# A change to a kernel

A Trainium2 kernel in raw Bass. Each change is traced through the code before it is run; then its result is given, and at the end why.

## The inputs

The reference program's inputs, by name, type and shape:

~~~text
x: float32 [64, 256, 512]
ctx_768: float32 [64, 256, 384]
L0_xattn_W_text: float32 [512, 512]
L0_xattn_b_text: float32 [512]
L0_xattn_W_audio: float32 [384, 512]
L0_xattn_b_audio: float32 [512]
L0_xattn_W_out: float32 [512, 512]
L0_xattn_b_out: float32 [512]
L0_xattn_g1: float32 [512]
L0_xattn_beta1: float32 [512]
L0_xattn_g2: float32 [512]
L0_xattn_beta2: float32 [512]
L0_xattn_g_out: float32 [512]
L0_xattn_beta_out: float32 [512]
~~~

## The kernel

This version passes the check below. Parts that the changes do not touch are left out, as marked.

~~~python
from contextlib import ExitStack
import numpy as np
import concourse.bass as bass
from concourse import mybir
F32 = mybir.dt.float32
F32R = mybir.dt.float32r
ALU = mybir.AluOpType
ACT = mybir.ActivationFunctionType
AX_X = mybir.AxisListType.X
P = 128
EPS = 1e-5
def cross_attention_kernel(nc, x_rows, xT, c_rows, cT, w_text, b_text, w_audio, b_audio, w_out, b_out,
                           g1, beta1, g2, beta2, g_out, beta_out, out):
    N, T, D = x_rows.shape[0], x_rows.shape[2], x_rows.shape[3]
    DC = c_rows.shape[3]
    H = w_text.shape[1]
    NB = 2
    LT = ST = T // NB
    L = S = LT * P
    DT, CT, HT = D // P, DC // P, H // P
    assert D == H == 4 * P and LT == ST == 2 and T == HT == DT and NB * L == 512 and N >= 6 and N % 2 == 0
    SCALE = float(1.0 / np.sqrt(np.float32(H)))
    with ExitStack() as stack:
        def sb(name, shape, dt=F32):
            return stack.enter_context(nc.sbuf_tensor(name, shape, dt))
        def bank(name):
            return stack.enter_context(nc.psum_tensor(name, [P, 512], F32))
        def sem(name):
            return stack.enter_context(nc.semaphore(name))
# ... lines 30 to 35 left out
        wao_hi, wao_lo = sb("wao_hi", [P, CT, H], F32R), sb("wao_lo", [P, CT, H], F32R)
# ... lines 37 to 46 left out
        c_hi, c_lo = sb("c_hi", [P, T, DC], F32R), sb("c_lo", [P, T, DC], F32R)
        y_rows = [sb(f"y_rows{n}", [P, T, H]) for n in range(2)]
# ... lines 49 to 55 left out
        probs = sb("probs", [P, T, S])
        pT_hi, pT_lo = sb("pT_hi", [P, NB, ST * L], F32R), sb("pT_lo", [P, NB, ST * L], F32R)
        pcT_hi, pcT_lo = sb("pcT_hi", [P, CT, T * P], F32R), sb("pcT_lo", [P, CT, T * P], F32R)
        y_bn, y_mv = sb("y_bn", [P, T, 6]), sb("y_mv", [P, T, 2])
        y_sc = sb("y_sc", [P, T, 3])
        neg_max = sb("neg_max", [P, T])
        row_sum, row_inv = sb("row_sum", [P, T]), sb("row_inv", [P, T])
        ones = probs[:, 0, 0:P]
        last_rows = xT_in
        wide = [bank(f"wide{t}") for t in range(T)]
        turn = [bank(f"turn{n}") for n in range(2)]
        scores_both = stack.enter_context(nc.psum_tensor("scores_both", [P, NB * 512], F32))
        score = [scores_both[:, 512 * b:512 * (b + 1)] for b in range(NB)]
        wa_stage, wt_stage, wo_stage, waT_stage = k_cols, q_cols, y_rows[1], y_rows[0]
        wa_loaded, wo_loaded, wt_loaded = sem("wa_loaded"), sem("wo_loaded"), sem("wt_loaded")
        columns_loaded, rows_loaded = sem("columns_loaded"), sem("rows_loaded")
        x_loaded = [sem(f"x_loaded{n}") for n in range(2)]
        c_loaded = sem("c_loaded")
        xT_loaded, cT_loaded = sem("xT_loaded"), sem("cT_loaded")
        stored = [sem(f"stored{t}") for t in range(T)]
        passed = sem("passed")
        ident_zeroed, ident_made = sem("ident_zeroed"), sem("ident_made")
        wa_summed, wa_mean_made = sem("wa_summed"), sem("wa_mean_made")
# ... lines 79 to 86 left out
        k_done, q_done, out_done = sem("k_done"), sem("q_done"), sem("out_done")
        k_var, q_var, pT_done = sem("k_var"), sem("q_var"), sem("pT_done")
        score_done, pc_done = sem("score_done"), sem("pc_done")
# ... lines 90 to 96 left out
        probs_made, pT_hi_made, pc_hi_made = sem("probs_made"), sem("pT_hi_made"), sem("pc_hi_made")
        xT_split, cT_split, pT_split, pc_split = sem("xT_split"), sem("cT_split"), sem("pT_split"), sem("pc_split")
        k_added, k_summed, k_sq_hi, k_sq_lo = sem("k_added"), sem("k_summed"), sem("k_sq_hi"), sem("k_sq_lo")
        q_added, q_summed, q_sq_hi, q_sq_lo = sem("q_added"), sem("q_summed"), sem("q_sq_hi"), sem("q_sq_lo")
        k_normed, q_normed = sem("k_normed"), sem("q_normed")
        kT_split, qT_split = sem("kT_split"), sem("qT_split")
        y_summed, y_stats, y_moments = sem("y_summed"), sem("y_stats"), sem("y_moments")
        q_scaled, neg_max_made, sums_inverted = sem("q_scaled"), sem("neg_max_made"), sem("sums_inverted")
        k_paired, q_paired = sem("k_paired"), sem("q_paired")
        y_var, y_rstd = sem("y_var"), sem("y_rstd")
        y_scales = sem("y_scales")
        c_hi_made, c_split, x_biased = sem("c_hi_made"), sem("c_split"), sem("x_biased")
        y_scaled, y_ready = sem("y_scaled"), sem("y_ready")
        x_last, last_biased = sem("x_last"), sem("last_biased")
        tail_log, tail_rstd, tail_scales = sem("tail_log"), sem("tail_rstd"), sem("tail_scales")
        tail_normed, tail_scaled, pool_ready = sem("tail_normed"), sem("tail_scaled"), sem("pool_ready")
        rows_gained, rows_ready = sem("rows_gained"), sem("rows_ready")
        def wait(eng, semaphore, value):
            if not isinstance(value, int) or value > 0:
                eng.wait_ge(semaphore, value)
        def wait_apart(eng, semaphore, value):
            if not isinstance(value, int) or value > 0:
                eng.wait_ge(semaphore, value)
                eng.sem_inc(passed, 1)
        def run_steps(eng, step):
            step(0, 0, first=True)
            step(1, 1)
            with eng.Fori(2, N - 2, 2) as i:
                step(i, 0)
                step(i + 1, 1)
            step(N - 2, 0)
            step(N - 1, 1, last=True)
        block = stack.enter_context(nc.Block())
        @block.sync
        def _(sp):
            def load_cT(i):
                sp.dma_start(cT_in[:], cT[i]).then_inc(cT_loaded, 16)
            def load_xT(i):
                sp.dma_start(xT_in[:], xT[i]).then_inc(xT_loaded, 16)
            def load_c(i):
                sp.dma_start(c_kept[:], c_rows[i]).then_inc(c_loaded, 16)
            def load_x(i, odd, t):
                sp.dma_start(y_rows[odd][:, t, :], x_rows[i, :, t, :]).then_inc(x_loaded[odd], 16)
            sp.dma_start(wa_stage[:, 0:CT, :], w_audio.rearrange("(t p) h -> p t h", p=P)).then_inc(wa_loaded, 16)
            load_cT(0)
            columns = [(ba_col, b_audio), (bt_col, b_text), (g1_col, g1), (beta1_col, beta1),
                       (g2_col, g2), (beta2_col, beta2)]
            rows = [(bao_row, b_out), (go_row, g_out), (betao_row, beta_out)]
            for to, of in columns:
                sp.dma_start(to[:], of.rearrange("(t p) -> p t", p=P),
                             allow_slow_non_contiguous=True).then_inc(columns_loaded, 16)
            sp.dma_start(wt_stage[:], w_text.rearrange("(t p) h -> p t h", p=P)).then_inc(wt_loaded, 16)
            load_xT(0)
            sp.dma_start(wo_stage[:], w_out.rearrange("(t p) h -> p t h", p=P)).then_inc(wo_loaded, 16)
            for to, of in rows:
                sp.dma_start(to[:], of.partition_broadcast(P)).then_inc(rows_loaded, 16)
            def store_y(j, odd, t):
                wait_apart(sp, y_ready, T * j + t + 1)
                sp.dma_start(out[j, :, t, :], y_rows[odd][:, t, :]).then_inc(stored[t], 16)
            load_c(0)
            def step(i, odd, first=False, last=False):
                if not last:
                    wait_apart(sp, cT_split, CT * (i + 1))
                    load_cT(i + 1)
                    if first:
                        sp.wait_ge(x0_split, DT)
                    else:
                        wait_apart(sp, xT_split, 16 * i)
                    load_xT(i + 1)
                if last:
                    sp.wait_ge(xT_split, 16 * (N - 1))
                    sp.dma_start(last_rows[:], x_rows[N - 1]).then_inc(x_last, 16)
                if first:
                    sp.wait_ge(wao_done, CT)
                elif isinstance(i, int) and i == 1:
                    sp.wait_ge(bao_done, 1)
                else:
                    for t in range(T):
                        store_y(i - 2, odd, t)
                for t in range(0 if last else T):
                    if not isinstance(i, int) or i >= 2:
                        wait_apart(sp, stored[t], 16 * (i - 1))
                    load_x(i, odd, t)
                if not last:
                    wait_apart(sp, c_split, T * (i + 1))
                    load_c(i + 1)
            run_steps(sp, step)
            for n, t in enumerate((0, 1)):
                sp.wait_ge(pool_ready, n + 1)
                sp.dma_start(out[N - 2, :, t, :], y_rows[0][:, t, :]).then_inc(stored[t], 16)
            for n, t in enumerate((2, 3)):
                sp.wait_ge(rows_ready, n + 1)
                sp.dma_start(out[N - 2, :, t, :], y_rows[0][:, t, :]).then_inc(stored[t], 16)
            for ready, count, t in ((pool_ready, 3, 0), (rows_ready, 3, 2), (pool_ready, 4, 1), (rows_ready, 4, 3)):
                sp.wait_ge(ready, count)
                sp.dma_start(out[N - 1, :, t, :], last_rows[:, t, :]).then_inc(stored[t], 16)
            for t in range(T):
                sp.wait_ge(stored[t], 16 * N)
        @block.tensor
        def _(pe):
            def product(to, terms, ready=None, count=0, also_ready=None):
                n = len(terms)
                for m, (a_hi, a_lo, b_hi, b_lo) in enumerate(terms):
                    if ready is not None:
                        pe.wait_ge(ready, count + m + 1)
                    if also_ready is not None:
                        pe.wait_ge(also_ready, m + 1)
                    nc.tensor.matmul(to, a_hi, b_hi, start=(m == 0), stop=False)
                    nc.tensor.matmul(to, a_hi, b_lo, start=False, stop=False)
                    done = nc.tensor.matmul(to, a_lo, b_hi, start=False, stop=(m == n - 1))
                return done
            def transposes(to, blocks):
                for m, b in enumerate(blocks):
                    done = nc.tensor.transpose(to[:, m * P:(m + 1) * P], b, ident[:])
                return done
            def project_k(i, h):
                if isinstance(i, int) and i == 0:
                    pe.wait_ge(waT_copied, h + 1)
                wait(pe, y_summed, T * (i - 2) + h + 1)
                cols = slice(h * P, (h + 1) * P)
                terms = [(wa_hi[:, d, cols], wa_lo[:, d, cols], cT_hi[:, d, :], cT_lo[:, d, :]) for d in range(CT)]
                at_begin = isinstance(i, int) and i == 0 and h == 0
                product(wide[h][:], terms, cT_split if h == 0 else None, CT * i,
                        wa_split if at_begin else None).then_inc(k_done, 1)
            def project_q(i, h, part=None):
# ... lines 222 to 234 left out
                if part != 0:
                    done.then_inc(q_done, 1)
            def mean_squares(i, to, sq_hi_made, sq_lo_made, var):
                pe.wait_ge(sq_hi_made, i + 1)
                nc.tensor.matmul(to, mean_of[:], sq_hi[:], start=True, stop=False)
                pe.wait_ge(sq_lo_made, i + 1)
                nc.tensor.matmul(to, mean_of[:], sq_lo[:], start=False, stop=True).then_inc(var, 1)
            def scores(i, b, l):
                at = LT * b + l
                rows, keys = slice(at * P, (at + 1) * P), slice(b * S, (b + 1) * S)
                done = product(score[b][:, l * S:(l + 1) * S],
                               [(qT_hi[:, h, rows], qT_lo[:, h, rows], kT_hi[:, h, keys], kT_lo[:, h, keys])
                                for h in range(HT)], qT_split if at == 0 else None, HT * i)
                if l == LT - 1:
                    done.then_inc(score_done, 1)
            def turned(of, b, s):
                return of[:, b, :].rearrange("p (l s c) -> p s l c", l=LT, s=ST)[:, s]
            def probs_context(j, d, batches=range(NB)):
                if d == 0:
                    pe.wait_ge(c_split, T * (j + 1))
                to = (score[0], score[1], turn[0])[d]
                cols = slice(d * P, (d + 1) * P)
                for b in batches:
                    if d == 0:
                        pe.wait_ge(pT_split, NB * j + b + 1)
                    done = product(to[:, b * L:(b + 1) * L],
                                   [(c_hi[:, ST * b + s, cols], c_lo[:, ST * b + s, cols],
                                     turned(pT_hi, b, s), turned(pT_lo, b, s))
                                    for s in range(ST)])
                if batches[-1] == NB - 1:
                    done.then_inc(pc_done, 1)
            def output_part(j, t, d):
                pe.wait_ge(pc_split, CT * j + d + 1)
                rows = slice(t * P, (t + 1) * P)
                hi, lo = pcT_hi[:, d, rows], pcT_lo[:, d, rows]
                nc.tensor.matmul(wide[t][:], hi, wao_hi[:, d, :], start=(d == 0), stop=False)
                nc.tensor.matmul(wide[t][:], hi, wao_lo[:, d, :], start=False, stop=False)
                done = nc.tensor.matmul(wide[t][:], lo, wao_hi[:, d, :], start=False, stop=(d == CT - 1))
                if d == CT - 1:
                    done.then_inc(out_done, 1)
            def output(j, t):
                for d in range(CT):
                    output_part(j, t, d)
            def fold_weights(d):
                if d == 0:
                    pe.wait_ge(waT_copied, HT)
                    pe.wait_ge(wo_loaded, 16)
                pe.wait_ge(q_centred, d + 1)
                for h in range(HT):
                    done = nc.tensor.matmul(wide[d][:], waT_stage[:, h, d * P:(d + 1) * P], wo_stage[:, h, :],
                                            start=(h == 0), stop=(h == HT - 1))
                done.then_inc(wao_done, 1)
            def fold_bias():
                pe.wait_ge(q_centred, HT)
                for h in range(HT):
                    done = nc.tensor.matmul(wide[CT][:], ba_col[:, h:h + 1].broadcast_to([P, P]), wo_stage[:, h, :],
                                            start=(h == 0), stop=(h == HT - 1))
                done.then_inc(bao_done, 1)
            pe.wait_ge(ident_made, 3)
            pe.wait_ge(wa_loaded, 16)
# ... lines 295 to 334 left out
                    fold_bias()
                pe.wait_ge(kT_split, HT * (i + 1))
                scores(i, 0, 0)
                scores(i, 0, 1)
                scores(i, 1, 0)
                scores(i, 1, 1)
                if first:
                    pe.wait_ge(wao_split, CT)
                    pe.wait_ge(bao_made, 1)
            run_steps(pe, step)
            pe.wait_ge(q_centred, HT * N)
            output(N - 2, T - 1)
            for b, d in ((0, 0), (0, 2), (0, 1), (1, 0), (1, 1), (1, 2)):
                if (b, d) == (0, 2):
                    pe.wait_ge(c_split, T * N)
                if (b, d) == (0, 1):
                    pe.wait_ge(pT_split, NB * N)
                probs_context(N - 1, d, range(b, b + 1))
            for t in range(T):
                output(N - 1, t)
        @block.scalar
        def _(act):
            def xT_high(i):
                act.wait_ge(xT_loaded, 16 * (i + 1))
                wait(act, q_done, T * i)
                nc.scalar.copy(xT_hi[:], xT_in[:]).then_inc(xT_hi_made, 1)
            def xT_minus(i):
                act.wait_ge(xT_hi_made, i + 1)
                nc.scalar.mul(xT_lo[:], xT_hi[:].bitcast(F32), -1.0).then_inc(xT_negated, 1)
            def c_high(i):
                act.wait_ge(c_loaded, 16 * (i + 1))
                wait(act, pc_done, CT * i)
                nc.scalar.copy(c_hi[:], c_kept[:]).then_inc(c_hi_made, 1)
            def cT_high(i, d):
                act.wait_ge(cT_loaded, 16 * (i + 1))
                wait(act, k_done, T * i)
                nc.scalar.copy(cT_hi[:, d, :], cT_in[:, d, :]).then_inc(cT_hi_made, 1)
            def pT_high(j, b):
                act.wait_ge(pT_done, j + 1)
                wait(act, pc_done, CT * j)
                nc.scalar.copy(pT_hi[:, b, :], score[b][:]).then_inc(pT_hi_made, 1)
            def pc_high(j, d):
                act.wait_ge(pc_done, CT * j + d + 1)
                wait(act, out_done, T * j)
                of = (score[0], score[1], turn[0])[d]
                nc.scalar.copy(pcT_hi[:, d, :], of[:]).then_inc(pc_hi_made, 1)
            def centre(to, h, bias, done, i, centred, squared):
                act.wait_ge(done, HT * i + h + 1)
                nc.scalar.activation(squares[:, h, :], wide[h][:], ACT.Square, bias=bias[:, h:h + 1]).then_inc(squared, 1)
                nc.scalar.activation(to[:, h, :], wide[h][:], ACT.Identity, bias=bias[:, h:h + 1]).then_inc(centred, 1)
            def k_centre(i, h):
                wait(act, kT_split, HT * (i - 1) + h + 1)
                wait(act, q_sq_lo if h == 3 else q_summed, i)
                centre(k_cols, h, bac_col, k_done, i, k_centred, k_squared)
            def q_centre(i, h):
                wait(act, qT_split, HT * (i - 1) + h + 1)
                act.wait_ge(k_sq_lo if h == 3 else k_summed, i + 1)
                centre(q_cols, h, btc_col, q_done, i, q_centred, q_squared)
            def rstd_of(i, of, var, log, rstd):
                act.wait_ge(var, i + 1)
                nc.scalar.activation(of[:], of[:], ACT.Ln, bias=eps[:]).then_inc(log, 1)
                act.wait_ge(log, i + 1)
                nc.scalar.activation(of[:], of[:], ACT.Exp, scale=-0.5).then_inc(rstd, 1)
            def k_high(i, h):
                act.wait_ge(k_normed, HT * i + h + 1)
                nc.scalar.activation(kT_hi[:, h, :], k_cols[:, h, :], ACT.Identity,
                                     bias=beta2_col[:, h:h + 1]).then_inc(kT_hi_made, 1)
            def q_high(i, h):
                act.wait_ge(q_normed, HT * i + h + 1)
                nc.scalar.activation(qT_hi[:, h, :], q_cols[:, h, :], ACT.Identity,
                                     bias=beta1_col[:, h:h + 1]).then_inc(qT_hi_made, 1)
            def y_norm(j, odd, t):
                act.wait_ge(y_scales, T * j + t + 1)
                nc.scalar.activation(y_rows[odd][:, t, :], y_rows[odd][:, t, :], ACT.Identity,
                                     scale=y_sc[:, t, 0:1], bias=y_sc[:, t, 1:2]).then_inc(y_normed, 1)
            def exponentials(i, b):
                act.wait_ge(neg_max_made, NB * i + b + 1)
                wait(act, pT_done, i)
                wait(act, sums_inverted, i)
                for l in range(LT):
                    at = LT * b + l
                    nc.scalar.activation(probs[:, at, :], score[b][:, l * S:(l + 1) * S], ACT.Exp,
                                         bias=neg_max[:, at:at + 1],
                                         accum_out=row_sum[:, at:at + 1]).then_inc(probs_made, 1)
            def wao_high(d):
                act.wait_ge(wao_done, d + 1)
                nc.scalar.copy(wao_hi[:, d, :], wide[d][:]).then_inc(wao_hi_made, 1)
            def wa_high():
                act.wait_ge(wa_mean_made, 1)
                for d in range(CT):
                    if d > 0:
                        cT_high(0, d)
                    nc.scalar.activation(wa_hi[:, d, :], wa_stage[:, d, :], ACT.Identity,
                                         bias=wa_mean[:, d:d + 1]).then_inc(wa_hi_made, 1)
            def waT_copy(h):
                act.wait_ge(waT_done, h + 1)
                nc.scalar.copy(waT_stage[:, h, 0:DC], wide[h][:, 0:DC]).then_inc(waT_copied, 1)
# ... lines 432 to 443 left out
            def step(i, odd, first=False, last=False):
# ... lines 445 to 499 left out
                exponentials(i, 0)
            def rstd_tail(at, t, n):
                j = N - 2 + at // T
                act.wait_ge(y_moments, T * j + t + n)
                nc.scalar.activation(y_sc[:, t:t + n, 2:3], y_mv[:, t:t + n, 1:2], ACT.Ln,
                                     bias=eps[:]).then_inc(tail_log, n)
                act.wait_ge(tail_log, at + n)
                nc.scalar.activation(y_sc[:, t:t + n, 0:1], y_sc[:, t:t + n, 2:3], ACT.Exp,
                                     scale=-0.5).then_inc(tail_rstd, n)
            def norm_tail(rows, t, count):
                act.wait_ge(tail_scales, count)
                nc.scalar.activation(rows[:, t, :], rows[:, t, :], ACT.Identity, scale=y_sc[:, t, 0:1],
                                     bias=y_sc[:, t, 1:2]).then_inc(tail_normed, 1)
            run_steps(act, step)
            rstd_tail(0, 0, 2)
            exponentials(N - 1, 1)
            for b in range(NB):
                pT_high(N - 1, b)
            norm_tail(y_rows[0], 0, 1)
            norm_tail(y_rows[0], 1, 2)
            rstd_tail(2, 2, 2)
            for d in range(CT):
                pc_high(N - 1, d)
            for t in range(T):
                rstd_tail(T + t, t, 1)
                if t < 2:
                    norm_tail(last_rows, t, t + 3)
        @block.vector
        def _(dve):
            def low(to, whole, hi):
                return nc.vector.tensor_tensor(to, whole, hi.bitcast(F32), ALU.subtract)
            def x0_low(d):
                dve.wait_ge(xT_hi_made, 1)
                low(xT_lo[:, d, :], xT_in[:, d, :], xT_hi[:, d, :]).then_inc(x0_split, 1)
            def cT_low(i, d):
                dve.wait_ge(cT_hi_made, CT * i + d + 1)
                low(cT_lo[:, d, :], cT_in[:, d, :], cT_hi[:, d, :]).then_inc(cT_split, 1)
            def turn_p(j, quadrants):
                dve.wait_ge(probs_made, T * (j + 1))
                Q = 32
                of = probs[:].rearrange("p t s -> p (t s)").rearrange("p (k c) -> p k c", c=P)
                to = scores_both[:].rearrange("p (k c) -> p k c", c=P)
                for a in quadrants:
                    for b in range(P // Q):
                        done = nc.vector.transpose(to[Q * b:Q * (b + 1), :, Q * a:Q * (a + 1)],
                                                   of[Q * a:Q * (a + 1), :, Q * b:Q * (b + 1)])
                if a == P // Q - 1:
                    done.then_inc(pT_done, 1)
            def pT_low(j, b):
                dve.wait_ge(pT_hi_made, NB * j + b + 1)
                low(pT_lo[:, b, :], score[b][:], pT_hi[:, b, :]).then_inc(pT_split, 1)
            def pc_low(j, d):
                dve.wait_ge(pc_hi_made, CT * j + d + 1)
                of = (score[0], score[1], turn[0])[d]
                low(pcT_lo[:, d, :], of[:], pcT_hi[:, d, :]).then_inc(pc_split, 1)
            def add_square(i, paired, squared, added):
                dve.wait_ge(paired, i + 1)
                dve.wait_ge(squared, HT * i + 3)
                nc.vector.tensor_tensor(squares[:, 2, :], squares[:, 0, :], squares[:, 2, :],
                                        ALU.add).then_inc(added, 1)
            def sum_squares(i, squared, added, summed):
                dve.wait_ge(added, i + 1)
                dve.wait_ge(squared, HT * (i + 1))
                nc.vector.tensor_tensor(squares[:, 3, :], squares[:, 2, :], squares[:, 3, :],
                                        ALU.add).then_inc(summed, 1)
            def split_sum(i, var_before, before, summed, hi_made, lo_made):
                wait(dve, var_before, before)
                dve.wait_ge(summed, i + 1)
                nc.vector.tensor_copy(sq_hi[:], squares[:, 3, :]).then_inc(hi_made, 1)
                dve.wait_ge(hi_made, i + 1)
                low(sq_lo[:], squares[:, 3, :], sq_hi[:]).then_inc(lo_made, 1)
            def norm(i, h, rs, cols, gain, centred, spread, normed):
                if h == 0:
                    dve.wait_ge(spread, i + 1)
                dve.wait_ge(centred, HT * i + h + 1)
                nc.vector.scalar_tensor_tensor(out=cols[:, h, :], in0=cols[:, h, :], scalar=gain[:, h:h + 1],
                                               in1=rs[:], op0=ALU.mult, op1=ALU.mult).then_inc(normed, 1)
            def shifted_low(i, h, lo, hi, cols, shift, hi_made, split):
                dve.wait_ge(hi_made, HT * i + h + 1)
                nc.vector.scalar_tensor_tensor(out=lo[:, h, :], in0=cols[:, h, :], scalar=shift[:, h:h + 1],
                                               in1=hi[:, h, :].bitcast(F32), op0=ALU.add,
                                               op1=ALU.subtract).then_inc(split, 1)
            def k_norm(i, h):
                norm(i, h, turn[0], k_cols, g2_col, k_centred, k_rstd, k_normed)
            def q_norm(i, h):
                norm(i, h, turn[1], q_cols, g1_col, q_centred, q_rstd, q_normed)
            def k_low(i, h):
                shifted_low(i, h, kT_lo, kT_hi, k_cols, beta2_col, kT_hi_made, kT_split)
            def q_low(i, h):
                shifted_low(i, h, qT_lo, qT_hi, q_cols, beta1_col, qT_hi_made, qT_split)
            def y_sum(j, odd, t):
                dve.wait_ge(out_done, T * j + t + 1)
                dve.wait_ge(x_biased, 16 * (j + 1))
                dve.wait_ge(sums_inverted, j + 1)
                rows = y_rows[odd][:, t, :]
                nc.vector.scalar_tensor_tensor(out=rows, in0=wide[t][:], scalar=row_inv[:, t:t + 1],
                                               in1=rows, op0=ALU.mult, op1=ALU.add).then_inc(y_summed, 1)
            def y_stat(j, odd, t):
                dve.wait_ge(y_summed, T * j + t + 1)
                nc.vector.bn_stats(y_bn[:, t, :], y_rows[odd][:, t, :]).then_inc(y_stats, 1)
            def y_moment(j, t):
                wait_apart(dve, y_stats, T * j + t + 1)
                nc.vector.bn_aggr(y_mv[:, t, :], y_bn[:, t, :]).then_inc(y_moments, 1)
            def maxima(i, b):
                tiles = slice(LT * b, LT * (b + 1))
                dve.wait_ge(score_done, NB * i + b + 1)
                nc.vector.reduce_max(neg_max[:, tiles], score[b][:].rearrange("p (l s) -> p l s", l=LT),
                                     AX_X, negate=True).then_inc(neg_max_made, 1)
            def invert_sums(j):
                dve.wait_ge(probs_made, T * (j + 1))
                nc.vector.reciprocal(row_inv[:], row_sum[:]).then_inc(sums_inverted, 1)
            def last_sum(t):
                dve.wait_ge(out_done, T * (N - 1) + t + 1)
                dve.wait_ge(last_biased, 16)
                dve.wait_ge(sums_inverted, N)
                rows = last_rows[:, t, :]
                nc.vector.scalar_tensor_tensor(out=rows, in0=wide[t][:], scalar=row_inv[:, t:t + 1],
                                               in1=rows, op0=ALU.mult, op1=ALU.add).then_inc(y_summed, 1)
                dve.wait_ge(y_summed, T * (N - 1) + t + 1)
                nc.vector.bn_stats(y_bn[:, t, :], rows).then_inc(y_stats, 1)
            def gain_rows(rows, j, t):
                dve.wait_ge(y_moments, T * j + t + 1)
                nc.vector.scalar_tensor_tensor(out=rows[:, t, :], in0=rows[:, t, :], scalar=y_mv[:, t, 0:1],
                                               in1=go_row[:], op0=ALU.subtract, op1=ALU.mult).then_inc(rows_gained, 1)
            def shift_rows(rows, at, t, n):
                dve.wait_ge(tail_rstd, at)
                dve.wait_ge(rows_gained, n)
                nc.vector.scalar_tensor_tensor(out=rows[:, t, :], in0=rows[:, t, :], scalar=y_sc[:, t, 0:1],
                                               in1=betao_row[:], op0=ALU.mult, op1=ALU.add).then_inc(rows_ready, 1)
            def weights_means(of, n, mean, summed, mean_made):
                nc.vector.reduce_sum(mean[:], of[:, 0:n, :], AX_X).then_inc(summed, 1)
                dve.wait_ge(summed, 1)
                nc.vector.tensor_scalar(mean[:], mean[:], -1.0 / H, None, ALU.mult).then_inc(mean_made, 1)
            def weights_low(to_lo, to_hi, of, d, mean, hi_made, split):
                dve.wait_ge(hi_made, d + 1)
                nc.vector.scalar_tensor_tensor(out=to_lo[:, d, :], in0=of[:, d, :], scalar=mean[:, d:d + 1],
                                               in1=to_hi[:, d, :].bitcast(F32), op0=ALU.add,
                                               op1=ALU.subtract).then_inc(split, 1)
            def wao_low(d):
                dve.wait_ge(wao_hi_made, d + 1)
                low(wao_lo[:, d, :], wide[d][:], wao_hi[:, d, :]).then_inc(wao_split, 1)
            def make_bao():
                dve.wait_ge(bao_done, 1)
                dve.wait_ge(rows_loaded, 16 * 3)
                nc.vector.tensor_tensor(bao_row[:], wide[CT][:], bao_row[:], ALU.add).then_inc(bao_made, 1)
            dve.wait_ge(wa_loaded, 16)
            weights_means(wa_stage, CT, wa_mean, wa_summed, wa_mean_made)
# ... lines 647 to 652 left out
            dve.wait_ge(b_summed, 1)
            nc.vector.tensor_scalar(b_mean[:], b_sum[:], -1.0 / H, None, ALU.mult).then_inc(b_mean_made, 1)
            dve.wait_ge(b_mean_made, 1)
            for n, (to, of) in enumerate(((bac_col, ba_col), (btc_col, bt_col))):
                nc.vector.tensor_scalar(to[:], of[:], b_mean[:, n:n + 1], None, ALU.add).then_inc(b_centred, 1)
            for of in (g1_col, beta1_col):
                nc.vector.tensor_scalar(of[:], of[:], SCALE, None, ALU.mult).then_inc(q_scaled, 1)
            dve.wait_ge(wt_loaded, 16)
            weights_means(wt_stage, DT, wt_mean, wt_summed, wt_mean_made)
            def step(i, odd, first=False, last=False):
# ... lines 663 to 709 left out
                if not last:
                    cT_low(i + 1, 0)
                    cT_low(i + 1, 1)
                if not first:
                    y_sum(j, 1 - odd, 0)
                    y_sum(j, 1 - odd, 1)
                if not last:
                    cT_low(i + 1, 2)
                maxima(i, 0)
                if not first:
                    y_sum(j, 1 - odd, 2)
                if last:
                    for t in (0, 1):
                        y_stat(j, 1 - odd, t)
                        y_moment(j, t)
                maxima(i, 1)
                if not first and not last:
                    y_sum(j, 1 - odd, 3)
                if not first and not last:
                    for t in range(T):
                        y_stat(j, 1 - odd, t)
                    for t in range(T):
                        y_moment(j, t)
            run_steps(dve, step)
            y_stat(N - 2, 0, 2)
            y_moment(N - 2, 2)
            turn_p(N - 1, range(4))
            pT_low(N - 1, 0)
            y_sum(N - 2, 0, 3)
            pT_low(N - 1, 1)
            dve.wait_ge(y_summed, T * (N - 1))
            invert_sums(N - 1)
            y_stat(N - 2, 0, 3)
            y_moment(N - 2, 3)
            gain_rows(y_rows[0], N - 2, 2)
            pc_low(N - 1, 0)
            pc_low(N - 1, 1)
            pc_low(N - 1, 2)
            gain_rows(y_rows[0], N - 2, 3)
            shift_rows(y_rows[0], 4, 2, 1)
            last_sum(0)
            dve.wait_ge(tail_scales, 2)
            y_moment(N - 1, 0)
            last_sum(1)
            y_moment(N - 1, 1)
            shift_rows(y_rows[0], 4, 3, 2)
            last_sum(2)
            y_moment(N - 1, 2)
            gain_rows(last_rows, N - 1, 2)
            shift_rows(last_rows, T + 3, 2, 3)
            last_sum(3)
            y_moment(N - 1, 3)
            gain_rows(last_rows, N - 1, 3)
            shift_rows(last_rows, T + 4, 3, 4)
        @block.gpsimd
        def _(pool):
            def scales(j, t):
                at = T * j + t + 2
                both = slice(t, t + 2)
                wait_apart(pool, y_moments, at)
                nc.gpsimd.tensor_scalar(y_sc[:, both, 2:3], y_mv[:, both, 1:2], EPS, 1.0, ALU.add,
                                        ALU.mult).then_inc(y_var, 2)
                pool.wait_ge(y_var, at)
                nc.gpsimd.tensor_tensor(y_sc[:, both, 0:1], y_sc[:, both, 2:3], neg_half[:, 0:2].rearrange("p (t o) -> p t o", o=1),
                                        ALU.pow).then_inc(y_rstd, 2)
                wait_apart(pool, y_rstd, at)
                for n in (t, t + 1):
                    nc.gpsimd.tensor_scalar(y_sc[:, n, 1:2], y_mv[:, n, 0:1], y_sc[:, n, 0:1], neg_one[:, 0:1],
                                            ALU.mult, ALU.mult).then_inc(y_scales, 1)
            def pair_squares(i, squared, paired):
                pool.wait_ge(squared, HT * i + 2)
                nc.gpsimd.tensor_tensor(squares[:, 0, :], squares[:, 0, :], squares[:, 1, :],
                                        ALU.add).then_inc(paired, 1)
            def add_xT(i):
                wait_apart(pool, xT_negated, i)
                nc.gpsimd.dma_start(xT_lo[:], xT_in[:], accum_op=ALU.add).then_inc(xT_split, 16)
            def split_c(i, t):
                if t == 0:
                    pool.wait_ge(c_hi_made, i + 1)
                nc.gpsimd.tensor_tensor(c_lo[:, t, :], c_kept[:, t, :], c_hi[:, t, :].bitcast(F32),
                                        ALU.subtract).then_inc(c_split, 1)
            def bias_x(i, odd):
                wait_apart(pool, x_loaded[odd], 8 * T * (i - odd) + 16 * T)
                wait_apart(pool, x_biased, 16 * i)
                nc.gpsimd.dma_start(y_rows[odd][:], bao_row[:].rearrange("p (o h) -> p o h", o=1).broadcast_to([P, T, H]),
                                    accum_op=ALU.add).then_inc(x_biased, 16)
            def finish_y(j, odd, t):
                rows = y_rows[odd][:, t, :]
                pool.wait_ge(y_normed, T * j + t + 1)
                nc.gpsimd.tensor_tensor(rows, rows, go_row[:], ALU.mult).then_inc(y_scaled, 1)
                pool.wait_ge(y_scaled, T * j + t + 1)
                nc.gpsimd.tensor_tensor(rows, rows, betao_row[:], ALU.add).then_inc(y_ready, 1)
            def bias_last():
                pool.wait_ge(x_last, 16)
                nc.gpsimd.dma_start(last_rows[:], bao_row[:].rearrange("p (o h) -> p o h", o=1).broadcast_to([P, T, H]),
                                    accum_op=ALU.add).then_inc(last_biased, 16)
            def tail_scale(t, count):
                pool.wait_ge(tail_rstd, count)
                nc.gpsimd.tensor_scalar(y_sc[:, t, 1:2], y_mv[:, t, 0:1], y_sc[:, t, 0:1], neg_one[:, 0:1],
                                        ALU.mult, ALU.mult).then_inc(tail_scales, 1)
            def gain_tail(of, t, n):
                pool.wait_ge(tail_normed, n)
                nc.gpsimd.tensor_tensor(of[:, t, :], of[:, t, :], go_row[:], ALU.mult).then_inc(tail_scaled, 1)
            def shift_tail(of, t, n):
                pool.wait_ge(tail_scaled, n)
                nc.gpsimd.tensor_tensor(of[:, t, :], of[:, t, :], betao_row[:], ALU.add).then_inc(pool_ready, 1)
# ... lines 816 to 863 left out
_INS = ["L0_xattn_W_text", "L0_xattn_b_text", "L0_xattn_W_audio", "L0_xattn_b_audio",
        "L0_xattn_W_out", "L0_xattn_b_out", "L0_xattn_g1", "L0_xattn_beta1", "L0_xattn_g2", "L0_xattn_beta2",
        "L0_xattn_g_out", "L0_xattn_beta_out"]
def kernel(**inputs):
# ... lines 868 to 873 left out
    B, L, D = x.shape
    DC = ctx.shape[2]
    N, TOK = B // 2, 2 * L
    T = TOK // P
    def rows(a):
        return a.reshape(N, T, P, a.shape[2]).transpose(0, 2, 1, 3)
    def columns(a):
        return a.reshape(N, TOK, a.shape[2] // P, P).transpose(0, 3, 2, 1)
# ... lines 882 to 884 left out
    for name, of in laid_out + [(name, inputs[name]) for name in _INS]:
        a = _np.ascontiguousarray(of)
        arrays[f"in_{name}"] = a
        args.append(nc.dram_tensor(f"in_{name}", a.shape, _mybir.dt.from_np(a.dtype), kind="ExternalInput").ap())
    out = nc.dram_tensor("out", arrays["in_x_rows"].shape, _mybir.dt.float32, kind="ExternalOutput").ap()
# ... lines 890 to 894 left out
~~~

## The check

Each version is built for the chip and then run in the instruction-level simulator with its race detector on. The run must end, and the outputs must be finite and agree with the reference within bounds. A version can fail by a data race, a semaphore race, a deadlock, NaN or inf, wrong values, a read of memory that it has not written, or a refusal by the build. The simulator fills memory that was never written with NaN and refuses most reads of bytes that still belong to an earlier tile.

## Change 1, to the kernel above

~~~diff
--- before.py
+++ after.py
@@ -107,10 +107,12 @@
         y_scales = sem("y_scales")
         c_hi_made, c_split, x_biased = sem("c_hi_made"), sem("c_split"), sem("x_biased")
         y_scaled, y_ready = sem("y_scaled"), sem("y_ready")
+        last_pT_done, last_pT_hi_made, last_pT_split = sem("last_pT_done"), sem("last_pT_hi_made"), sem("last_pT_split")
         x_last, last_biased = sem("x_last"), sem("last_biased")
         tail_log, tail_rstd, tail_scales = sem("tail_log"), sem("tail_rstd"), sem("tail_scales")
         tail_normed, tail_scaled, pool_ready = sem("tail_normed"), sem("tail_scaled"), sem("pool_ready")
         rows_gained, rows_ready = sem("rows_gained"), sem("rows_ready")
+        last_pc_done, last_pc_hi, last_pc_split = sem("last_pc_done"), sem("last_pc_hi"), sem("last_pc_split")
         def wait(eng, semaphore, value):
             if not isinstance(value, int) or value > 0:
                 eng.wait_ge(semaphore, value)
@@ -181,11 +183,8 @@
                     wait_apart(sp, c_split, T * (i + 1))
                     load_c(i + 1)
             run_steps(sp, step)
-            for n, t in enumerate((0, 1)):
-                sp.wait_ge(pool_ready, n + 1)
-                sp.dma_start(out[N - 2, :, t, :], y_rows[0][:, t, :]).then_inc(stored[t], 16)
-            for n, t in enumerate((2, 3)):
-                sp.wait_ge(rows_ready, n + 1)
+            for ready, count, t in ((rows_ready, 1, 2), (pool_ready, 1, 0), (rows_ready, 2, 3), (pool_ready, 2, 1)):
+                sp.wait_ge(ready, count)
                 sp.dma_start(out[N - 2, :, t, :], y_rows[0][:, t, :]).then_inc(stored[t], 16)
             for ready, count, t in ((pool_ready, 3, 0), (rows_ready, 3, 2), (pool_ready, 4, 1), (rows_ready, 4, 3)):
                 sp.wait_ge(ready, count)
@@ -249,6 +248,10 @@
                     done.then_inc(score_done, 1)
             def turned(of, b, s):
                 return of[:, b, :].rearrange("p (l s c) -> p s l c", l=LT, s=ST)[:, s]
+            def turn_last_p(b):
+                pe.wait_ge(probs_made, T * (N - 1) + LT * (b + 1))
+                transposes(score[b], [probs[:, LT * b + l, s * P:(s + 1) * P] for l in range(LT)
+                                      for s in range(ST)]).then_inc(last_pT_done, 1)
             def probs_context(j, d, batches=range(NB)):
                 if d == 0:
                     pe.wait_ge(c_split, T * (j + 1))
@@ -341,17 +344,40 @@
                 if first:
                     pe.wait_ge(wao_split, CT)
                     pe.wait_ge(bao_made, 1)
+            def last_context(b, d):
+                to = (turn[0], turn[1], score[0])[d]
+                cols = slice(d * P, (d + 1) * P)
+                product(to[:, b * L:(b + 1) * L],
+                        [(c_hi[:, ST * b + s, cols], c_lo[:, ST * b + s, cols],
+                          turned(pT_hi, b, s), turned(pT_lo, b, s))
+                         for s in range(ST)]).then_inc(last_pc_done, 1)
+            def last_output(t):
+                rows = slice(t * P, (t + 1) * P)
+                for d in range(CT):
+                    pe.wait_ge(last_pc_split, CT * (t // LT) + d + 1)
+                    hi, lo = pcT_hi[:, d, rows], pcT_lo[:, d, rows]
+                    nc.tensor.matmul(wide[t][:], hi, wao_hi[:, d, :], start=(d == 0), stop=False)
+                    nc.tensor.matmul(wide[t][:], hi, wao_lo[:, d, :], start=False, stop=False)
+                    done = nc.tensor.matmul(wide[t][:], lo, wao_hi[:, d, :], start=False, stop=(d == CT - 1))
+                done.then_inc(out_done, 1)
             run_steps(pe, step)
+            turn_last_p(0)
             pe.wait_ge(q_centred, HT * N)
             output(N - 2, T - 1)
-            for b, d in ((0, 0), (0, 2), (0, 1), (1, 0), (1, 1), (1, 2)):
-                if (b, d) == (0, 2):
-                    pe.wait_ge(c_split, T * N)
-                if (b, d) == (0, 1):
-                    pe.wait_ge(pT_split, NB * N)
-                probs_context(N - 1, d, range(b, b + 1))
-            for t in range(T):
-                output(N - 1, t)
+            turn_last_p(1)
+            pe.wait_ge(c_split, T * N)
+            pe.wait_ge(q_normed, HT * N)
+            for b in range(NB):
+                pe.wait_ge(last_pT_split, b + 1)
+                for d in range(CT):
+                    last_context(b, d)
+            pe.wait_ge(y_summed, T * (N - 2) + 2)
+            last_output(0)
+            last_output(1)
+            pe.wait_ge(rows_ready, 1)
+            last_output(2)
+            pe.wait_ge(rows_ready, 2)
+            last_output(3)
         @block.scalar
         def _(act):
             def xT_high(i):
@@ -373,6 +399,9 @@
                 act.wait_ge(pT_done, j + 1)
                 wait(act, pc_done, CT * j)
                 nc.scalar.copy(pT_hi[:, b, :], score[b][:]).then_inc(pT_hi_made, 1)
+            def last_pT_high(b):
+                act.wait_ge(last_pT_done, b + 1)
+                nc.scalar.copy(pT_hi[:, b, :], score[b][:]).then_inc(last_pT_hi_made, 1)
             def pc_high(j, d):
                 act.wait_ge(pc_done, CT * j + d + 1)
                 wait(act, out_done, T * j)
@@ -510,16 +539,26 @@
                 act.wait_ge(tail_scales, count)
                 nc.scalar.activation(rows[:, t, :], rows[:, t, :], ACT.Identity, scale=y_sc[:, t, 0:1],
                                      bias=y_sc[:, t, 1:2]).then_inc(tail_normed, 1)
+            def last_pc_high(b, d):
+                if (b, d) == (0, 0):
+                    act.wait_ge(out_done, T * (N - 1))
+                act.wait_ge(last_pc_done, CT * b + d + 1)
+                of, cols = (turn[0], turn[1], score[0])[d], slice(b * L, (b + 1) * L)
+                nc.scalar.copy(pcT_hi[:, d, cols], of[:, cols]).then_inc(last_pc_hi, 1)
             run_steps(act, step)
+            act.wait_ge(pc_done, CT * (N - 1))
+            last_pT_high(0)
+            exponentials(N - 1, 1)
             rstd_tail(0, 0, 2)
-            exponentials(N - 1, 1)
-            for b in range(NB):
-                pT_high(N - 1, b)
+            last_pT_high(1)
+            rstd_tail(2, 2, 1)
+            for d in range(CT):
+                last_pc_high(0, d)
             norm_tail(y_rows[0], 0, 1)
+            for d in range(CT):
+                last_pc_high(1, d)
             norm_tail(y_rows[0], 1, 2)
-            rstd_tail(2, 2, 2)
-            for d in range(CT):
-                pc_high(N - 1, d)
+            rstd_tail(3, 3, 1)
             for t in range(T):
                 rstd_tail(T + t, t, 1)
                 if t < 2:
@@ -548,6 +587,9 @@
             def pT_low(j, b):
                 dve.wait_ge(pT_hi_made, NB * j + b + 1)
                 low(pT_lo[:, b, :], score[b][:], pT_hi[:, b, :]).then_inc(pT_split, 1)
+            def last_pT_low(b):
+                dve.wait_ge(last_pT_hi_made, b + 1)
+                low(pT_lo[:, b, :], score[b][:], pT_hi[:, b, :]).then_inc(last_pT_split, 1)
             def pc_low(j, d):
                 dve.wait_ge(pc_hi_made, CT * j + d + 1)
                 of = (score[0], score[1], turn[0])[d]
@@ -608,24 +650,35 @@
             def invert_sums(j):
                 dve.wait_ge(probs_made, T * (j + 1))
                 nc.vector.reciprocal(row_inv[:], row_sum[:]).then_inc(sums_inverted, 1)
+            def wide_sum(rows, j, t):
+                dve.wait_ge(out_done, T * j + t + 1)
+                dve.wait_ge(sums_inverted, j + 1)
+                nc.vector.scalar_tensor_tensor(out=wide[t][:], in0=wide[t][:], scalar=row_inv[:, t:t + 1],
+                                               in1=rows[:, t, :], op0=ALU.mult, op1=ALU.add).then_inc(y_summed, 1)
+            def wide_stat(j, t):
+                dve.wait_ge(y_summed, T * j + t + 1)
+                nc.vector.bn_stats(y_bn[:, t, :], wide[t][:]).then_inc(y_stats, 1)
             def last_sum(t):
                 dve.wait_ge(out_done, T * (N - 1) + t + 1)
-                dve.wait_ge(last_biased, 16)
                 dve.wait_ge(sums_inverted, N)
                 rows = last_rows[:, t, :]
                 nc.vector.scalar_tensor_tensor(out=rows, in0=wide[t][:], scalar=row_inv[:, t:t + 1],
                                                in1=rows, op0=ALU.mult, op1=ALU.add).then_inc(y_summed, 1)
                 dve.wait_ge(y_summed, T * (N - 1) + t + 1)
                 nc.vector.bn_stats(y_bn[:, t, :], rows).then_inc(y_stats, 1)
-            def gain_rows(rows, j, t):
+            def gain_wide(j, t):
                 dve.wait_ge(y_moments, T * j + t + 1)
-                nc.vector.scalar_tensor_tensor(out=rows[:, t, :], in0=rows[:, t, :], scalar=y_mv[:, t, 0:1],
+                nc.vector.scalar_tensor_tensor(out=wide[t][:], in0=wide[t][:], scalar=y_mv[:, t, 0:1],
                                                in1=go_row[:], op0=ALU.subtract, op1=ALU.mult).then_inc(rows_gained, 1)
-            def shift_rows(rows, at, t, n):
+            def shift_wide(rows, at, t, n):
                 dve.wait_ge(tail_rstd, at)
                 dve.wait_ge(rows_gained, n)
-                nc.vector.scalar_tensor_tensor(out=rows[:, t, :], in0=rows[:, t, :], scalar=y_sc[:, t, 0:1],
+                nc.vector.scalar_tensor_tensor(out=rows[:, t, :], in0=wide[t][:], scalar=y_sc[:, t, 0:1],
                                                in1=betao_row[:], op0=ALU.mult, op1=ALU.add).then_inc(rows_ready, 1)
+            def last_pc_low(b, d):
+                dve.wait_ge(last_pc_hi, CT * b + d + 1)
+                of, cols = (turn[0], turn[1], score[0])[d], slice(b * L, (b + 1) * L)
+                low(pcT_lo[:, d, cols], of[:, cols], pcT_hi[:, d, cols]).then_inc(last_pc_split, 1)
             def weights_means(of, n, mean, summed, mean_made):
                 nc.vector.reduce_sum(mean[:], of[:, 0:n, :], AX_X).then_inc(summed, 1)
                 dve.wait_ge(summed, 1)
@@ -716,12 +769,13 @@
                 if not last:
                     cT_low(i + 1, 2)
                 maxima(i, 0)
-                if not first:
-                    y_sum(j, 1 - odd, 2)
                 if last:
+                    wide_sum(y_rows[1 - odd], j, 2)
                     for t in (0, 1):
                         y_stat(j, 1 - odd, t)
                         y_moment(j, t)
+                elif not first:
+                    y_sum(j, 1 - odd, 2)
                 maxima(i, 1)
                 if not first and not last:
                     y_sum(j, 1 - odd, 3)
@@ -731,36 +785,39 @@
                     for t in range(T):
                         y_moment(j, t)
             run_steps(dve, step)
-            y_stat(N - 2, 0, 2)
+            last_pT_low(0)
+            wide_stat(N - 2, 2)
             y_moment(N - 2, 2)
-            turn_p(N - 1, range(4))
-            pT_low(N - 1, 0)
-            y_sum(N - 2, 0, 3)
-            pT_low(N - 1, 1)
+            gain_wide(N - 2, 2)
+            last_pT_low(1)
+            wide_sum(y_rows[0], N - 2, 3)
+            shift_wide(y_rows[0], 3, 2, 1)
+            for d in range(CT):
+                last_pc_low(0, d)
+            wide_stat(N - 2, 3)
+            for d in range(CT):
+                last_pc_low(1, d)
+            y_moment(N - 2, 3)
+            gain_wide(N - 2, 3)
             dve.wait_ge(y_summed, T * (N - 1))
             invert_sums(N - 1)
-            y_stat(N - 2, 0, 3)
-            y_moment(N - 2, 3)
-            gain_rows(y_rows[0], N - 2, 2)
-            pc_low(N - 1, 0)
-            pc_low(N - 1, 1)
-            pc_low(N - 1, 2)
-            gain_rows(y_rows[0], N - 2, 3)
-            shift_rows(y_rows[0], 4, 2, 1)
+            shift_wide(y_rows[0], 4, 3, 2)
+            dve.wait_ge(last_biased, 16)
             last_sum(0)
             dve.wait_ge(tail_scales, 2)
             y_moment(N - 1, 0)
             last_sum(1)
             y_moment(N - 1, 1)
-            shift_rows(y_rows[0], 4, 3, 2)
-            last_sum(2)
+            wide_sum(last_rows, N - 1, 2)
+            wide_stat(N - 1, 2)
             y_moment(N - 1, 2)
-            gain_rows(last_rows, N - 1, 2)
-            shift_rows(last_rows, T + 3, 2, 3)
-            last_sum(3)
+            gain_wide(N - 1, 2)
+            wide_sum(last_rows, N - 1, 3)
+            wide_stat(N - 1, 3)
             y_moment(N - 1, 3)
-            gain_rows(last_rows, N - 1, 3)
-            shift_rows(last_rows, T + 4, 3, 4)
+            shift_wide(last_rows, T + 3, 2, 3)
+            gain_wide(N - 1, 3)
+            shift_wide(last_rows, T + 4, 3, 4)
         @block.gpsimd
         def _(pool):
             def scales(j, t):
~~~

### Trace

**Step 1. Hunks in order.**
- Semaphores: adds `last_pT_done`, `last_pT_hi_made`, `last_pT_split`, `last_pc_done`, `last_pc_hi`, `last_pc_split`.
- SP tail: the stores of `out[N-2]` are reordered to tiles 2, 0, 3, 1 on `rows_ready` and `pool_ready`.
- PE `turn_last_p(b)`: four fp32 transposes of `probs` into `score[b]`.
- PE `last_context(b, d)`: writes columns `b*L:(b+1)*L` of `(turn[0], turn[1], score[0])[d]`. `last_output(t)` writes `wide[t]`. The PE tail is new.
- ACT: `last_pT_high` reads `score[b]`, and `last_pc_high(b, d)` reads half of the bank for d. The tail is reordered and `rstd_tail(2,2,2)` is split in two.
- DVE: adds `last_pT_low`, `wide_sum`, `wide_stat`, `gain_wide`, `shift_wide` (working in `wide[t]`) and `last_pc_low`. The `last_biased` wait is hoisted. The last step and the tail are new.

**Step 2. Constants.** P=128, T=HT=4, LT=ST=NB=2, L=S=256, and CT=3 from the three-element bank tuples. `kernel`, `project_q` and the `step` bodies are partly left out and are not relied on.

**Step 3. `turn_last_p`: is `score[b]` overwritten before its readers finish?** b=0 waits `probs_made >= 4(N-1)+2` and b=1 waits for 4N. These are the Exp activations that read `score[b]`, and they follow `neg_max_made`, so `maxima` is done as well. Block m = 2l+s lands at columns 128m, which matches `"p (l s c)"` in `turned`. An fp32 transpose into an fp32 bank is legal. This closes on `probs_made`.

**Step 4. pT split.** `last_pT_high(b)` waits `last_pT_done >= b+1`. The earlier PE readers of `pT_hi` are covered by `act.wait_ge(pc_done, CT*(N-1))`. `last_pT_low(b)` follows through `last_pT_hi_made`. ACT and DVE therefore take turns on `score[b]`.

**Step 5. `last_context(0, d)`: are the old contents of the banks still needed?**
- `turn[1]` holds the q rstd, covered by `q_normed >= HT*N`.
- `turn[0]` holds the k rstd, covered through `kT_split`. Its pc data of j=N-2 is covered by `output(N-2,3)` waiting on `pc_split`.
- `score[0]` is covered by `last_pT_split >= 1`.

`start=True` for b=1 clears the written-bits of the bank but not its data. The b=0 group is already complete, so its values survive.

**Step 6. `last_context(1, d)` against `last_pc_high(0, d)` and `last_pc_low(0, d)`.** The PE loop is:

`pe.wait_ge(last_pT_split, b + 1)` then `last_context(b, d)` for d = 0..2.

- b=0 writes columns 0:256 of `turn[0]`, `turn[1]`, `score[0]`, and `last_pc_done` goes 1, 2, 3.
- b=1 writes columns 256:512 of the same three banks, and the count goes 4, 5, 6. Its only wait is `last_pT_split >= 2`.

ACT `last_pc_high(0,0)` waits `last_pc_done >= 1` and reads `turn[0][:, 0:256]` on all 128 partitions. DVE `last_pc_low(0,0)` then reads the same half after `last_pc_hi >= 1`.

Does `last_pT_split >= 2` come after those reads? `last_pT_low(1)` stands before `last_pc_low(0, d)` in the DVE tail, and `last_pT_high(1)` stands before `last_pc_high(0, d)` in the ACT tail. The count therefore reaches 2 before either read is issued, and it orders nothing here.

In the other direction, the reads wait only for counts 1 to 3, not 4 to 6. PE goes from (0,2) straight into (1,0) and writes `turn[0]` while ACT and then DVE read the other half of that bank. The same holds for `turn[1]` and `score[0]`.

The bytes are disjoint. The Trainium skill, "PSUM — Partial Sum Buffer", states that two engines on one bank and quadrant collide even on disjoint columns, and that PSUM must be guarded by bank rather than by address.

The removed code avoided this: `probs_context` incremented `pc_done` only `if batches[-1] == NB - 1`, so readers started after both halves were written. That guard left with the block. The result is an unordered PE write and ACT/DVE read in one bank, present on every schedule.

**Step 7. Readers of b=1.** `last_pc_high(1,0)` on ACT reads `turn[0][:, 256:512]` after `last_pc_done >= 4`. DVE's `last_pc_low(0,0)` reads `turn[0][:, 0:256]`, and ACT never waits on `last_pc_split`. This is a second unordered pair in the same bank, read against read, which the same page also counts as a collision.

**Step 8. `pcT_hi` and `pcT_lo`.** `act.wait_ge(out_done, T*(N-1))` covers the reads by `output(N-2, ·)`. `last_output(t)` waits `last_pc_split >= 3*(t//2)+d+1`, which is 1..3 for t=0,1 (columns 0:256) and 4..6 for t=2,3. The indices agree.

**Step 9. `wide[t]` reuse.**
- `last_output(0)` and `last_output(1)` follow `y_summed >= 4(N-2)+2`, the two `y_sum` reads.
- `last_output(2)` waits `rows_ready >= 1`, from `shift_wide(y_rows[0],3,2,1)`.
- `last_output(3)` waits for 2.
- On DVE the chain sum, stat, moment, gain, shift is linked by `y_summed`, `y_stats`, `y_moments` and `rows_gained`.
- Each op has one PSUM tensor input and an fp32 PSUM write, which is legal.
- `wide_sum` drops the `x_biased` wait, but `y_sum(j,·,0)` earlier on DVE already made it.

**Step 10. Counts and deadlock.** `tail_rstd` goes 2, 3, 4, then 5..8.
- `shift_wide` with at=3 needs `rstd_tail(2,2,1)`. That needs `y_moment(N-2,2)`, which is issued earlier, after `last_pT_low(0)`.
- at=4 needs `rstd_tail(3,3,1)`, reached after `last_pc_high(1,2)`. That needs only `last_pT_split >= 2` on PE.
- `last_output(0)` gives `out_done` for `last_sum(0)` independently of `rows_ready >= 2`.
- `turn_last_p(1)` needs `exponentials(N-1,1)`, which ACT reaches after `last_pT_high(0)`.

No cycle appears. `y_summed`, `y_stats` and `y_moments` keep tile order 2, 3, 0, 1, 2, 3.

**Step 11. Small buffers.**
- `invert_sums(N-1)` follows `y_summed >= 4(N-1)`, so the old `row_inv` has been read.
- `rstd_tail(4,0,1)` rewrites `y_sc[:,0]` after `norm_tail` read it on ACT. It sits behind `y_moments`, which follows `tail_scales >= 2`. A same-engine write-after-read remains with several instructions in between, and it arises later than step 6.
- `y_moment(N-1,2)` rewrites `y_mv[:,2]`. ACT's earlier read is covered by `tail_rstd >= 3`, which DVE waited on.
- SP waits `rows_ready` 1, 2 for tiles 2, 3 and `pool_ready` 1, 2 for tiles 0, 1, which matches the producers.

**Step 12. Forecast.** No build refusal, deadlock or unwritten read was found. The first fault is step 6: PE's `last_context(1, d)` writes a bank that ACT and DVE read for b=0, with no semaphore in either direction. Step 7 follows it. A pass is possible only if the detector tracks PSUM by bytes alone. The check counts bank conflicts as data races, so a data race is forecast.

Verdict before the run: it fails with a data race (chance of passing: 17 in 100).

### Result

The version failed with a data race.

~~~text
PsumBankConflict: PSUM bank conflict (core 0): PE WRITE(turn0) and the earlier Activation READ(turn0) both use PSUM bank 4, partitions 0-31, and nothing orders them: the earlier instruction is Activation instruction #1512 and engine PE is only synchronized with Activation instructions through #1509.
Prior Instruction I-2765 : ACT TensorCopy wait:S[last_pc_done]>=1 out=[dt.float32r@pcT_hi_set:[[1536, 128], [1, 256]]] in=[dt.float32@turn0_set:[[512, 128], [1, 256]]]  update:S[last_pc_hi]++1
Current Instruction I-1928 :  PE Matmult wait:S[last_pT_split]>=2 out=[dt.float32@turn0_set+256:[[512, 128], [1, 256]]] in=[dt.float32r@pT_hi_set+512:[[1024, 128], [256, 2], [1, 128]], dt.float32r@c_hi_set+768:[[1536, 128], [1, 128]]] start_tensor_calc=True stop_tensor_calc=False tile_size=(128, 128) tile_position=(0, 0) 
~~~

## Trying a fix

Step 6 found it: Activation #1512 is `last_pc_high(0, 0)` reading `turn0` (bank 4); PE's write at `turn0`+256, after only `last_pT_split` >= 2, is `last_context(1, 0)`. Waiting for `last_pc_split` at `d + 1` orders all three banks, and step 7's reads as well.

~~~diff
--- before.py
+++ after.py
@@ -371,4 +371,6 @@
                 pe.wait_ge(last_pT_split, b + 1)
                 for d in range(CT):
+                    if b > 0:
+                        pe.wait_ge(last_pc_split, d + 1)
                     last_context(b, d)
             pe.wait_ge(y_summed, T * (N - 2) + 2)
~~~

Count d + 1 comes from `last_pc_low(0, d)`, which follows the ACT copy, so PE writes each second half after both reads, and `last_pc_high(1, d)` follows that write. The new wait needs only first-half contexts, the second pT split and the tile-2 chain, all independent of b=1, so no cycle appears. A hidden fault in the rewritten tail or left-out Pool lines remains the main risk. Chance of passing: 87 in 100.

The patched version passed the check.

The run confirms that the wait closes the reported conflict without a deadlock in the simulator; the patched version was not run on a chip. It cures the fault and gives up the overlap of a bank's second-half writes with its first-half reads. The forecast's "needs only" is false: `last_pc_low(0, d)` also stands behind `wide_sum(y_rows[0], N - 2, 3)`, which needs tile 3's `out_done`. The check found no other fault; the Pool tail calls are left out and cannot be judged from the print.

## Why change 1 failed

The deciding rule comes from the Trainium skill, "PSUM — Partial Sum Buffer": two engines on one bank and quadrant must be ordered, whatever the columns. Before the change, `probs_context` also filled both halves, but it raised `pc_done` only `if batches[-1] == NB - 1`.

By that page, an overlap on a chip raises `PSUM_COLLISION` (status 1004) and colliding reads mostly return wrong data (not run).

The trace in hindsight. Step 6 decided it and named the pair in the message.

One sentence in step 6 is false: "The count therefore reaches 2 before either read is issued". Nothing holds ACT's `last_pc_high(0, 0)` behind DVE's `last_pT_low(1)`, so it may run before or after; the conclusion that the pair is unordered stands.

Step 10's "needs only `last_pT_split >= 2`" is false. PE also waits on `c_split` and `q_normed`, and ACT first passes `norm_tail` on `tail_scales >= 1`, whose Pool calls are left out. In the patched version PE waits on `last_pc_split` there too.

Step 9's "Each op has one PSUM tensor input and an fp32 PSUM write" is false. Only `wide_sum` and `gain_wide` write `wide[t]`. `wide_stat` and `shift_wide` write SBUF, and `y_moment` touches no PSUM. The ops stay legal.

The result settles that the detector tracks banks. Step 7's ACT/DVE read pair is real in the code but unreported; the patched version orders it through PE, which raises `last_pc_done` to 4 only after DVE's first split. Step 11's `y_sc` lines stand unchanged there. The write-after-read that step 11 says "remains" is ordered: ACT raises `last_pc_hi` to 4 after `norm_tail(y_rows[0], 0, 1)`, DVE waits for that count before `y_moment(N - 1, 0)`, and `rstd_tail(4, 0, 1)` waits on `y_moments`.

To carry over. When a change signals a PSUM result earlier, per half of a bank instead of after the whole bank is written, check that every later matmul and every access by another engine in that bank × quadrant is ordered against the early reader, because disjoint columns do not separate them.
